# Shared-expert squared ReLU moved from the vector engine to the scalar engine, with the vector engine's Q/K splits and value write placed later in the slot schedule

A Trainium2 kernel in raw Bass, reviewed for correctness before it was run.

## The reference

~~~python
import numpy as np
import jax
import jax.numpy as jnp
def _softmax(x, axis=-1):
    return jax.nn.softmax(x, axis=axis)
def _gelu(x):
    return jax.nn.gelu(x, approximate=True)
def _silu(x):
    return jax.nn.silu(x)
def _sigmoid(x):
    return jax.nn.sigmoid(x)
def _layernorm(x, axis=-1, eps=1e-05):
    m = jnp.mean(x, axis=axis, keepdims=True)
    v = jnp.var(x, axis=axis, keepdims=True)
    return (x - m) / jnp.sqrt(v + eps)
def _scatter_add(tgt, idx, src, axis=0):
    return tgt.at[idx].add(src)
def _segment_sum(src, seg, n):
    return jax.ops.segment_sum(src, seg, n)
kernel_name = 'mk_prb_d1_jaxref_r8_855086'
def setup_inputs(seed: int=0):
    np.random.seed(seed)
    _w = jnp.asarray
    def _L0_attn_setup():
        import jax, jax.numpy as jnp
        import numpy as np
        DIM = 128
        NUM_HEADS = 16
        key = jax.random.key(seed)
        k_x, k_qw, k_qb, k_pw, k_pb = jax.random.split(key, 5)
        x = jax.random.normal(k_x, (2, 256, DIM), dtype=jnp.float32)
        s = 1.0 / np.sqrt(DIM)
        qkv_w = jax.random.uniform(k_qw, (3 * DIM, DIM), minval=-s, maxval=s, dtype=jnp.float32)
        qkv_b = jax.random.uniform(k_qb, (3 * DIM,), minval=-s, maxval=s, dtype=jnp.float32)
        proj_w = jax.random.uniform(k_pw, (DIM, DIM), minval=-s, maxval=s, dtype=jnp.float32)
        proj_b = jax.random.uniform(k_pb, (DIM,), minval=-s, maxval=s, dtype=jnp.float32)
        return {'x': x, 'qkv_w': qkv_w, 'qkv_b': qkv_b, 'proj_w': proj_w, 'proj_b': proj_b}
    _L0_attn_in = _L0_attn_setup()
    def _L0_ffn_setup():
        import jax, jax.numpy as jnp
        import numpy as np
        B, T, D, H, E, TOPK = (2, 256, 128, 512, 8, 2)
        def sq_relu(x):
            return jnp.square(jax.nn.relu(x))
        key = jax.random.key(seed)
        ks = jax.random.split(key, 6)
        s = 0.02
        return {'x': jax.random.normal(ks[0], (B, T, D), dtype=jnp.float32), 'W_router': jax.random.normal(ks[1], (D, E), dtype=jnp.float32) * s, 'W_up': jax.random.normal(ks[2], (E, D, H), dtype=jnp.float32) * s, 'W_down': jax.random.normal(ks[3], (E, H, D), dtype=jnp.float32) * s, 'W_sh_up': jax.random.normal(ks[4], (D, H), dtype=jnp.float32) * s, 'W_sh_down': jax.random.normal(ks[5], (H, D), dtype=jnp.float32) * s}
    _L0_ffn_in = _L0_ffn_setup()
    _d = {'L0_attn_x': _L0_attn_in['x'], 'L0_attn_qkv_w': _L0_attn_in['qkv_w'], 'L0_attn_qkv_b': _L0_attn_in['qkv_b'], 'L0_attn_proj_w': _L0_attn_in['proj_w'], 'L0_attn_proj_b': _L0_attn_in['proj_b'], 'L0_ffn_W_router': _L0_ffn_in['W_router'], 'L0_ffn_W_up': _L0_ffn_in['W_up'], 'L0_ffn_W_down': _L0_ffn_in['W_down'], 'L0_ffn_W_sh_up': _L0_ffn_in['W_sh_up'], 'L0_ffn_W_sh_down': _L0_ffn_in['W_sh_down']}
    _x0 = _d['L0_attn_x']
    _d['L0_attn_x'] = jax.random.normal(jax.random.fold_in(jax.random.key(seed), 1), (16, 256, 128), dtype=_x0.dtype)
    del _x0
    return _d
def reference(L0_attn_x, L0_attn_qkv_w, L0_attn_qkv_b, L0_attn_proj_w, L0_attn_proj_b, L0_ffn_W_router, L0_ffn_W_up, L0_ffn_W_down, L0_ffn_W_sh_up, L0_ffn_W_sh_down):
    def _L0_attn_ref(x, qkv_w, qkv_b, proj_w, proj_b):
        import jax, jax.numpy as jnp
        import numpy as np
        DIM = 128
        NUM_HEADS = 16
        B, N, C = x.shape
        H = NUM_HEADS
        D = C // H
        qkv = x @ qkv_w.T + qkv_b
        qkv = qkv.reshape(B, N, 3, H, D)
        q, k, v = (qkv[:, :, i].transpose(0, 2, 1, 3) for i in range(3))
        scale = D ** (-0.5)
        attn = jnp.einsum('bhnd,bhmd->bhnm', q, k) * scale
        attn = jax.nn.softmax(attn, axis=-1)
        out = jnp.einsum('bhnm,bhmd->bhnd', attn, v)
        out = out.transpose(0, 2, 1, 3).reshape(B, N, C)
        return out @ proj_w.T + proj_b
    def _L0_ffn_ref(x, W_router, W_up, W_down, W_sh_up, W_sh_down):
        import jax, jax.numpy as jnp
        import numpy as np
        B, T, D, H, E, TOPK = (2, 256, 128, 512, 8, 2)
        def sq_relu(x):
            return jnp.square(jax.nn.relu(x))
        Bb, Tt, Dd = x.shape
        x_flat = x.reshape(-1, Dd)
        N = x_flat.shape[0]
        logits = x_flat @ W_router
        probs = jax.nn.sigmoid(logits)
        topk_probs, topk_idx = jax.lax.top_k(probs, TOPK)
        topk_probs = topk_probs / (jnp.sum(topk_probs, axis=-1, keepdims=True) + 1e-06)
        combine = jnp.zeros((N, E), dtype=x.dtype).at[jnp.arange(N)[:, None], topk_idx].add(topk_probs)
        out = sq_relu(x_flat @ W_sh_up) @ W_sh_down
        for e in range(E):
            h = sq_relu(x_flat @ W_up[e])
            out = out + combine[:, e:e + 1] * (h @ W_down[e])
        return out.reshape(Bb, Tt, Dd)
    x = L0_attn_x
    xn = _layernorm(x, axis=-1)
    x = x + _L0_attn_ref(xn, L0_attn_qkv_w, L0_attn_qkv_b, L0_attn_proj_w, L0_attn_proj_b) + _L0_ffn_ref(xn, L0_ffn_W_router, L0_ffn_W_up, L0_ffn_W_down, L0_ffn_W_sh_up, L0_ffn_W_sh_down)
    return x
_drawn_inputs = setup_inputs
def setup_inputs(seed=0):
    import zlib
    import numpy as np
    out = dict(_drawn_inputs(seed))
    spreads = {}
    factors = {'L0_ffn_W_router': 3.229, 'L0_ffn_W_up': 3.105, 'L0_ffn_W_down': 2.84}
    for name, (base, spread) in spreads.items():
        noise = np.random.default_rng([zlib.crc32(name.encode()), seed]).standard_normal(out[name].shape)
        drawn = base * np.exp(spread * noise) if base else spread * noise
        out[name] = jnp.asarray(drawn.astype(out[name].dtype))
    for name, factor in factors.items():
        out[name] = (out[name] * factor).astype(out[name].dtype)
    return out
~~~

## The kernel before

This version passed the check below.

Parts that the change does not touch are left out, as marked.

~~~python
from contextlib import ExitStack
import concourse.bass as bass
from concourse import mybir
F32 = mybir.dt.float32
F32R = mybir.dt.float32r
I32 = mybir.dt.int32
ALU = mybir.AluOpType
ACT = mybir.ActivationFunctionType
AX_X = mybir.AxisListType.X
P = 128
B, T, D = 16, 256, 128
NH, HD = 16, 8
GROUPS, LANES = 4, 4
TT = T // P
TILES = B * TT
E, H = 8, 512
HC = H // P
FFNS = E + 1
SCALE = HD ** -0.5
EPS = 1e-5
SLOTS = 8
VW = HD + 1
CHUNK = 4
CHUNKS = TILES // CHUNK
PART = [8, 16, 24]
QLO, KLO = 1, 2
NU = 16
NC = 2
NT = TILES * 2 + E
PAIRS = NT // 2
LATE = FFNS - 4
ROUTED_AT = 6
FILL = {4: ("up", 0), 8: ("up", 1), 15: ("down", 0)}
PREPARE = {(-2, 5): 1, (-2, 6): 2, (-2, 7): 3, (-1, 0): 4, (-1, 2): 5, (-1, 4): 6, (-1, 6): 7}
FINAL = {13: ((12, 5),), 14: ((13, 5),), 15: ((14, 5),), 16: ((15, 5),)}
def build(nc, x, wqkvT, bqkv, wprojT, bproj, w_router, w_up, w_down, w_sup, w_sdown, slots, results, out):
    with ExitStack() as ctx:
        def sb(name, shape, dt=F32):
            return ctx.enter_context(nc.sbuf_tensor(name, shape, dt))
        def bank(name):
            return ctx.enter_context(nc.psum_tensor(name, [P, 512], F32))
        def sem(name):
            return ctx.enter_context(nc.semaphore(name))
        X = sb("X", [P, TILES, D])
# ... lines 45 to 59 left out
        BVP = sb("BVP", [P, 2 * D])
# ... lines 61 to 75 left out
        G = sb("G", [P, 2, 2 * TT, D])
# ... lines 77 to 83 left out
        V = sb("V", [P, 2, TT, NH * VW + 32 - VW + 1])
        PT = sb("PT", [P, 4, 512])
        Mx = sb("Mx", [P, 2, TT, LANES, 2])
        NM = sb("NM", [8, 2, T], F32R)
        OS = sb("OS", [P, 2, 2, T])
        rs = sb("rs", [P, 2, 2 * TT * LANES])
        AN = sb("AN", [P, TT, D])
        AT = sb("AT", [P, T])
        R = sb("R", [P, 2 * T])
        hT = sb("hT", [P, HC, T])
        rows = PT[0:1].rearrange("p a b -> p (a b)")
        sel = G[:, 0, 0:2, :]
        raw = (G[:, 1].rearrange("p a d -> p (a d)"), spare)
        rawsh = OS[:, 0].rearrange("p g t -> p (g t)")
        wst = G[:, 1].rearrange("p a d -> p (a d)")[:, 0:3 * D]
        xs = hT[:].rearrange("p c (k d) -> p (c k) d", d=D)
        rr = OS[:].rearrange("p n g t -> p n (g t)")
        hr = PT[:, 0:2, :].rearrange("p k (c m) -> p k c m", c=HC)
# ... lines 102 to 172 left out
        s_e = sem("s_e")
        s_t01 = sem("s_t01")
        s_t23 = sem("s_t23")
        s_nm = sem("s_nm")
        s_os = sem("s_os")
        s_at = sem("s_at")
        s_r = sem("s_r")
        s_mx = sem("s_mx")
        s_qk01 = sem("s_qk01")
        s_qk23 = sem("s_qk23")
        s_v = sem("s_v")
        s_rs = sem("s_rs")
        s_nrm = sem("s_nrm")
        s_up = sem("s_up")
        s_h = sem("s_h")
        s_dwn = sem("s_dwn")
        s_cmb = sem("s_cmb")
        s_res = sem("s_res")
# ... lines 191 to 194 left out
        s_out = sem("s_out")
        def wait(eng, s, n):
            if not (isinstance(n, int) and n <= 0):
                eng.wait_ge(s, n)
# ... lines 199 to 225 left out
        def chunk_at(b, j):
            return PREPARE.get((b, j)) if isinstance(b, int) else None
        def finals(b):
            first = (b - (ROUTED_AT + 1)) * 2
            return FINAL[b] if isinstance(b, int) else ((first, 5), (first + 1, 6))
        block = ctx.enter_context(nc.Block())
        @block.sync
        def _(sp):
# ... lines 234 to 260 left out
            def body(b, r, F, A, N, Q, S):
# ... lines 262 to 264 left out
                if N:
                    sp.wait_ge(s_qk23, 2 * (b + 1) + 1)
                    spread(1, 1 - r, s_qb23)
                    sp.wait_ge(s_nm, 2 * (b + 1) + 1)
                    maxima(0, 1 - r, s_nmA)
                if Q:
                    sp.wait_ge(s_qk01, 2 * (b + 2) + 1)
                    spread(0, r, s_qb01)
                if N:
# ... lines 274 to 317 left out
        def _(pool):
# ... lines 319 to 369 left out
                    pool.wait_ge(s_u[k], 16 * ((e + 1) // 2))
                    nc.gpsimd.tensor_copy(Uh[:, e, :], raw[k][:]).then_inc(s_uh, 1)
                    pool.wait_ge(s_uh, e + 1)
                    nc.gpsimd.tensor_tensor(Ul[:, e, :], raw[k][:], Uh[:, e, :].bitcast(F32),
                                            ALU.subtract).then_inc(s_ul, 1)
                    if e + 2 < FFNS:
                        pool.wait_ge(s_ul, e + 1)
                        load_upper(e + 2)
            def load_upper(e):
                k = (e - 1) % 2
                pool.dma_start(raw[k][:], w_up[e - 1]).then_inc(s_u[k], 16)
            pool.wait_ge(s_lo, 1)
            fetch(0, 0)
            fetch(1, 1)
            selectors()
            pool.wait_ge(s_ul, 1)
            load_upper(1)
            load_upper(2)
            pool.wait_ge(s_bias, 1)
            shares = {1: range(0, 2), 2: range(2, 10), 3: range(10, 18), 4: range(18, 26), 5: range(26, 32)}
            for b in range(B):
                add_bias(b, b % 2)
                if b + 2 < B:
                    pool.wait_ge(s_up, (b + 1) * NC)
                    if b < CHUNKS * 2 - 2 and b % 2 == 0:
                        pool.wait_ge(s_lo, b // 2 + 2)
                    fetch(b + 2, b % 2)
                if b == 0:
                    split_upper(range(1, 5))
                if b in shares:
                    if b == 1:
                        pool.wait_ge(s_pos, 2)
                        pool.wait_ge(s_zero, 32)
                    dispatch(shares[b])
                if b == 5:
                    split_upper(range(5, 7))
                if b == ROUTED_AT:
                    split_upper(range(7, 9))
                if b == ROUTED_AT + 1:
                    pool.wait_ge(s_yst[0], 8 * PAIRS)
                    pool.wait_ge(s_yst[1], 8 * PAIRS)
                if ROUTED_AT < b < 13:
                    collect(2 * b - 2 * (ROUTED_AT + 1))
                    collect(2 * b - 2 * (ROUTED_AT + 1) + 1)
                if b >= 13:
                    collect(b - 1)
            collect(B - 1)
        @block.scalar
        def _(act):
            def high_part(c):
                act.wait_ge(s_xnT, c + 1)
                nc.scalar.activation(xTh[:, 512 * c:512 * c + 512], tbank[c % 2][:], ACT.Copy).then_inc(s_hi, 1)
            def roots(k, t0, t1):
                act.wait_ge(s_stat, k)
                nc.scalar.activation(nrm[:, 1, t0:t1], nrm[:, 0, t0:t1], ACT.Sqrt).then_inc(s_sq, 1)
            roots(1, 0, 2 * CHUNK)
            high_part(0)
            roots(2, 2 * CHUNK, TILES)
            act.wait_ge(s_bias, 1)
            act.wait_ge(s_u0, 16)
            nc.scalar.activation(Uh[:, 0, :], rawsh, ACT.Copy).then_inc(s_uh, 1)
            def after(b):
                if b == -2:
                    act.wait_ge(s_zs, 1)
                    half = NT * P // 2
                    for k in range(2):
                        act.dma_start(slots[k * half:k * half + half].rearrange("(p t) d -> p t d", p=P),
                                      zeros[:].unsqueeze(1).to_broadcast([P, NT // 2, D])).then_inc(s_zero, 16)
                    for e in range(LATE - 1):
                        act.dma_start(Dn[:, e + 1], w_down[e].rearrange("(c p) d -> p c d", p=P)).then_inc(s_dn, 16)
                if b == -1:
                    act.wait_ge(s_lg, CHUNKS)
                    nc.scalar.activation(table(0).rearrange("p t e -> p (t e)"), obank[:, 0:TILES * E], ACT.Exp,
                                         scale=-1.0).then_inc(s_sig, 1)
            def ffn(b, k):
                if k in FILL and FILL[k][0] == "up":
                    n = FILL[k][1]
                    act.wait_ge(s_up, b * NC + n + 1)
                    wait(act, s_h, b * NC + n)
                    nc.scalar.activation(R[:], fbank[:], ACT.Relu).then_inc(s_r, 1)
            def partial(b, r, n, qk, produced, s_t, freed):
                act.wait_ge(produced, 2 * b + qk + 1)
                wait(act, freed[0], freed[1])
                for g in range(2):
                    ins = nc.scalar.activation(tmp[:, qk, g, :], pbank[:, g * T:g * T + T], ACT.Identity,
                                               bias=bias[:, 10 + 4 * qk + 2 * n + g:11 + 4 * qk + 2 * n + g],
                                               scale=bias[:, 8 + qk:9 + qk])
                ins.then_inc(s_t, 1)
            def keep_output(b, n):
                act.wait_ge(s_pv, b * 8 + 4 * n + 4)
                wait(act, s_tr, 2 * b + n - 1)
                nc.scalar.activation(OS[:, n], obank[:].rearrange("p (g q) -> p g q", g=2), ACT.Copy).then_inc(s_os, 1)
            def keep_maxima(b, n, loaded):
                act.wait_ge(s_mt, 2 * b + n + 1)
                wait(act, loaded, 64 * b)
                nc.scalar.activation(NM[:, n, :], wbank[0:8, 0:T], ACT.Copy).then_inc(s_nm, 1)
            def body(b, r, F, A, N, Q, S):
                for j in range(SLOTS):
                    for u in (2 * j, 2 * j + 1):
                        if A:
                            act.wait_ge(s_st, b * NU + u + 1)
                            wait(act, s_pv, b * 8 + j - 1)
                            nc.scalar.activation(PT[:, u % 4, :], tbank[u % 2][:], ACT.Exp, scale=SCALE).then_inc(s_e, 1)
                        if F and u == 2:
                            keep_output(b - 1, 1)
                        if A and u == 10:
                            keep_output(b, 0)
                    if N and j < 2:
                        partial(b + 1, 1 - r, 1, j, s_p23, s_t23, (s_qk01, 2 * (b + 1) + j + 1))
                    if Q and j in (4, 5):
                        partial(b + 2, r, 0, j - 4, s_p01, s_t01, (s_qk23, 2 * (b + 1) + j - 3))
                    if N:
                        ffn(b + 1, 2 * j)
                    if A and j == 0:
                        keep_maxima(b, 1, s_nmB)
                    if F and j == 3:
                        act.wait_ge(s_ant, b)
                        wait(act, s_y, b - 1)
                        nc.scalar.activation(AT[:], wbank[:, 0:T], ACT.Copy).then_inc(s_at, 1)
                    if N and j == 4:
                        keep_maxima(b + 1, 0, s_nmA)
                    if chunk_at(b, j):
                        high_part(chunk_at(b, j))
                    if N:
                        ffn(b + 1, 2 * j + 1)
            def step(p, i, c):
                if has(p + 1):
                    act.wait_ge(s_xt, p + 2)
                    nc.scalar.activation(xrh[:].rearrange("p k d -> p (k d)"), sbank[0][:, 0:2 * P],
                                         ACT.Copy).then_inc(s_xh, 1)
                if has(p):
                    for k in range(2):
                        act.wait_ge(s_ht, p * 2 + (k + 1))
                        nc.scalar.activation(hr[:, k].rearrange("p c m -> p (c m)"), (wbank, fbank)[k][:],
                                             ACT.Square).then_inc(s_hr, 1)
            batches(body, act, after=after, routed=lambda: steps(step, act))
        @block.vector
        def _(dve):
            chain = [0]
            def link(ins):
                chain[0] += 1
                ins.then_inc(s_dve, 1)
                dve.wait_ge(s_dve, chain[0])
            def statistics(t0, t1):
                for t in range(t0, t1):
                    nc.vector.bn_stats(st6[:, t, :], X[:, t, :]).then_inc(s_dve, 1)
                chain[0] += t1 - t0
                dve.wait_ge(s_dve, chain[0])
                for t in range(t0, t1):
                    nc.vector.bn_aggr(mv[:, t, :], st6[:, t, :]).then_inc(s_dve, 1)
                chain[0] += t1 - t0
                dve.wait_ge(s_dve, chain[0])
                nc.vector.tensor_scalar(nrm[:, 0, t0:t1], mv[:, t0:t1, 1], EPS, None, ALU.add).then_inc(s_stat, 1)
            def inverse_roots(k, t0, t1):
                dve.wait_ge(s_sq, k)
                v, y, z, w = (nrm[:, n, t0:t1] for n in range(4))
                link(nc.vector.reciprocal(z, y))
                link(nc.vector.tensor_tensor(w, z, z, ALU.mult))
                link(nc.vector.tensor_tensor(w, w, v, ALU.mult))
                link(nc.vector.tensor_scalar(w, w, -0.5, 1.5, ALU.mult, ALU.add))
                link(nc.vector.tensor_tensor(y, w, z, ALU.mult))
            def standardise(c):
                for t in range(CHUNK * c, CHUNK * c + CHUNK):
                    ins = nc.vector.tensor_scalar(X[:, t, :], X[:, t, :], mv[:, t, 0:1], nrm[:, 1, t:t + 1],
                                                  ALU.subtract, ALU.mult)
                ins.then_inc(s_xn, 1)
            def low_part(c):
# ... lines 537 to 579 left out
            for qk in range(2):
                nc.vector.tensor_scalar(bias[:, 10 + 4 * qk:14 + 4 * qk], bias[:, 4 * qk:4 * qk + 4],
                                        bias[:, 8 + qk:9 + qk], None, ALU.mult)
            nc.vector.tensor_copy(BVP[:], wbank[:, 128:384]).then_inc(s_bias, 1)
            inverse_roots(2, 2 * CHUNK, TILES)
# ... lines 585 to 591 left out
            def choose(j):
                p, work, rest = table(0), table(3), table(4)
                wt = wte[:].unsqueeze(1).to_broadcast([P, TILES, E])
                def best(k, src):
                    link(nc.vector.tensor_reduce(rm[:, k, :], src, AX_X, ALU.max))
                    link(nc.vector.tensor_tensor(work, src, bc(rm[:, k, :]), ALU.is_equal))
                    link(nc.vector.tensor_tensor(work, work, wt, ALU.mult))
                def first(k):
                    link(nc.vector.tensor_reduce(rm[:, 2, :], work, AX_X, ALU.max))
                    link(nc.vector.tensor_tensor(table(1 + k), work, bc(rm[:, 2, :]), ALU.is_equal))
                if j == 0:
                    for e in range(E):
                        nc.vector.memset(wte[:, e:e + 1], float(E - e))
                    dve.wait_ge(s_sig, 1)
                    link(nc.vector.tensor_scalar(p, p, 1.0, None, ALU.add))
                if j == 1:
                    link(nc.vector.reciprocal(p, p))
                if j == 2:
                    best(0, p)
                if j == 3:
                    first(0)
                if j == 4:
                    link(nc.vector.tensor_scalar(rest, table(1), -2.0, None, ALU.mult))
                    link(nc.vector.tensor_tensor(rest, rest, p, ALU.add))
                if j == 5:
                    best(1, rest)
                if j == 6:
                    first(1)
                    nc.vector.tensor_tensor(table(5), table(1), table(2), ALU.add).then_inc(s_M, 1)
                if j == 7:
                    link(nc.vector.tensor_tensor(rm[:, 2, :], rm[:, 0, :], rm[:, 1, :], ALU.add))
                    link(nc.vector.tensor_scalar(rm[:, 2, :], rm[:, 2, :], 1e-6, None, ALU.add))
                    link(nc.vector.reciprocal(rm[:, 3, :], rm[:, 2, :]))
                    for k in range(2):
                        link(nc.vector.tensor_tensor(rm[:, k, :], rm[:, k, :], rm[:, 3, :], ALU.mult))
            def place(j):
                before, total, spot = table(6), table(7), table(0)
                turns = [total, table(3), table(4)]
                half = TILES * E
                def sums(k):
                    a, o = turns[0 if k == 1 else 1 + k % 2], turns[2 - k % 2]
                    step = 1 << (k - 1)
                    nc.vector.tensor_copy(o[:, 0:step], a[:, 0:step])
                    link(nc.vector.tensor_tensor(o[:, step:], a[:, step:], a[:, 0:TILES - step], ALU.add))
                levels = TILES.bit_length() - 1
                upto = turns[2 - levels % 2]
                if j == 0:
                    dve.wait_ge(s_cnt, 1)
                    nc.vector.memset(cnt[:, 4, :], 0.0)
                    nc.vector.tensor_copy(before.rearrange("p t e -> p (t e)"), fbank[:, 0:half]).then_inc(s_cntr, 1)
                    nc.vector.tensor_copy(total.rearrange("p t e -> p (t e)"), fbank[:, half:2 * half]).then_inc(s_cntr, 1)
                    dve.wait_ge(s_cntr, 2)
                if j == 1:
                    for k in range(1, 1 + levels):
                        sums(k)
                if j == 2:
                    cmp = spot.rearrange("p t e -> p (t e)").rearrange("p (e t) -> p e t", e=E)
                    link(nc.vector.tensor_tensor(cmp, upto[:, TILES - 1, :].unsqueeze(2).to_broadcast([P, E, TILES]),
                                                 thr[:].unsqueeze(1).to_broadcast([P, E, TILES]), ALU.is_gt))
                    link(nc.vector.tensor_reduce(cnt[:, 0, :], cmp, AX_X, ALU.add))
                    for c in range(3):
                        step = 1 << c
                        nc.vector.tensor_copy(cnt[:, c + 1, 0:step], cnt[:, c, 0:step])
                        link(nc.vector.tensor_tensor(cnt[:, c + 1, step:], cnt[:, c, step:], cnt[:, c, 0:E - step], ALU.add))
                    link(nc.vector.tensor_scalar(cnt[:, 4, 1:E], ends[:, 0:E - 1], float(P), None, ALU.mult))
                if j == 3:
                    link(nc.vector.tensor_tensor(spot[:, 1:], before[:, 1:], upto[:, 0:TILES - 1], ALU.add))
                    link(nc.vector.tensor_copy(spot[:, 0:1], before[:, 0:1]))
                    link(nc.vector.tensor_tensor(spot, spot, cnt[:, 4, :].unsqueeze(1).to_broadcast([P, TILES, E]), ALU.add))
                if j in (3, 4):
                    k = j - 3
                    link(nc.vector.tensor_tensor(before, spot, table(1 + k), ALU.mult))
                    link(nc.vector.tensor_reduce(rm[:, 2, :], before, AX_X, ALU.add))
                    nc.vector.tensor_copy(pos[:, k, :], rm[:, 2, :]).then_inc(s_pos, 1)
                    dve.wait_ge(s_pos, k + 1)
                if j == 7:
                    nc.vector.memset(tex[:], 0.0).then_inc(s_tex, 1)
                    dve.wait_ge(s_tex, 1)
                    for e in range(E - 1):
                        link(nc.vector.scalar_tensor_tensor(out=tex[:], in0=tix[:], scalar=ends[0:1, e:e + 1],
                                                            in1=tex[:], op0=ALU.is_ge, op1=ALU.add))
                    nc.vector.tensor_scalar(texi[:], tex[:], 1.0, float(H), ALU.add, ALU.mult).then_inc(s_tex, 1)
            def ffn(b, k, q):
                if k not in FILL:
                    return
                kind, n = FILL[k]
                if kind == "up":
                    dve.wait_ge(s_r, b * NC + n + 1)
                    wait(dve, s_dwn, b)
                    nc.vector.tensor_tensor(hT[:, 2 * n:2 * n + 2, :].rearrange("p c m -> p (c m)"), R[:], R[:],
                                            ALU.mult).then_inc(s_h, 1)
                else:
                    dve.wait_ge(s_dwn, b + 1)
                    dve.wait_ge(s_xrb, b + 1)
                    y = xr[:, q, :]
                    nc.vector.tensor_tensor(y, fbank[:, 0:T], y, ALU.add).then_inc(s_cmb, 1)
            def split(b, r, n, qk, s_t, done):
                dve.wait_ge(s_t, 2 * b + qk + 1)
                if qk == 0:
                    wait(dve, (s_qb01, s_qb23)[n], 64 * b)
                for g in range(2):
                    dst = Qd[:, 2 * n + g, :] if qk == 0 else Kd[:, r, 2 * n + g, :]
                    ins = nc.vector.scalar_tensor_tensor(
                        out=dst, in0=pbank[:, g * T:g * T + T], scalar=bias[:, 4 * qk + 2 * n + g:4 * qk + 2 * n + g + 1],
                        in1=tmp[:, qk, g, :].bitcast(F32), op0=ALU.add, op1=ALU.subtract)
                ins.then_inc(done, 1)
            def normalise(b, n):
                dve.wait_ge(s_tr, 2 * b + n + 1)
                wait(dve, s_ant, b)
                m = wbank[:].rearrange("p (q h c) -> p q h c", q=TT, c=32)
                nc.vector.reciprocal(rs[:, n, :].rearrange("p (q h c) -> p q h c", q=TT, c=1), m[:, :, :, 8:9]).then_inc(s_rs, 1)
                dve.wait_ge(s_rs, 2 * b + n + 1)
                nc.vector.tensor_tensor(
                    AN[:, :, 64 * n:64 * n + 64].rearrange("p q (h d) -> p q h d", d=HD), m[:, :, :, 0:8],
                    rs[:, n, :].rearrange("p (q h) -> p q h", q=TT).unsqueeze(3).to_broadcast([P, TT, 8, HD]),
                    ALU.mult).then_inc(s_nrm, 1)
            def body(b, r, F, A, N, Q, S):
                for j in range(SLOTS):
                    if chunk_at(b, j):
                        prepare(chunk_at(b, j))
                    if at(b, 0):
                        choose(j)
                    if at(b, 1):
                        place(j)
                    for h in (2 * j, 2 * j + 1):
                        if N:
                            dve.wait_ge(s_s, (b + 1) * NU + h + 1)
                            wait(dve, s_mt, 2 * b + 1 + h // 8)
                            nc.vector.tensor_reduce(Mx[:, h // 8, :, h % 4, (h // 4) % 2],
                                                    sbank[h % 2][:].rearrange("p (q k) -> p q k", q=TT), AX_X, ALU.max,
                                                    negate=True).then_inc(s_mx, 1)
                    if N and j < 2:
                        split(b + 1, 1 - r, 1, j, s_t23, s_qk23)
                    if N and j == 2:
                        dve.wait_ge(s_vps, b + 2)
                        nc.vector.tensor_tensor(
                            V[:, 1 - r, :, 0:NH * VW].rearrange("p t (h c) -> p t h c", c=VW)[:, :, :, 0:HD],
                            pbank[:, 0:2 * D].rearrange("p (t h d) -> p t h d", t=TT, d=HD),
                            BVP[:, 0:D].rearrange("p (h d) -> p h d", d=HD).unsqueeze(1).to_broadcast([P, TT, NH, HD]),
                            ALU.add).then_inc(s_v, 1)
                    if Q and j in (4, 5):
                        split(b + 2, r, 0, j - 4, s_t01, s_qk01)
                    if N:
                        ffn(b + 1, 2 * j, 1 - r)
                    if F and j == 2:
                        normalise(b - 1, 1)
                    if F and j == 5:
                        dve.wait_ge(s_y, b)
                        dve.wait_ge(s_cmb, b)
                        dve.wait_ge(s_scat[1 - r], (b - 1 - (1 - r)) * 32 + 64)
                        nc.vector.tensor_tensor(Xf[:, bass.ds((b - 1) * TT * D, TT * D)], wbank[:, 0:T],
                                                xr[:, 1 - r, :], ALU.add).then_inc(s_res, 1)
                    if A and j == 6:
                        normalise(b, 0)
                    if S:
                        for c, place_ in finals(b):
                            if place_ == j:
                                finish(c, c % 2 if isinstance(c, int) else j - 5)
                    if N:
                        ffn(b + 1, 2 * j + 1, 1 - r)
            def finish(c, q):
                dve.wait_ge(s_res, c + 1)
                dve.wait_ge(s_G[q], (c // 2 + 1) * 64 if isinstance(c, int) else (c - (0, 1)[q]) * 32 + 64)
                for k in range(2):
                    for t in range(TT):
                        o = Xf[:, bass.ds((c * TT + t) * D, D)]
                        w = rm[:, k, bass.ds(c * TT + t, 1)]
                        ins = nc.vector.scalar_tensor_tensor(out=o, in0=G[:, q, k * TT + t, :], scalar=w, in1=o,
                                                             op0=ALU.mult, op1=ALU.add)
                        if k == 0:
                            ins.then_inc(s_f0, 1)
                    if k == 0:
                        dve.wait_ge(s_f0, (c + 1) * TT)
                ins.then_inc(s_fin, 1)
            def after(b):
                if b == -1:
                    low_part(CHUNKS - 1)
            def step(p, i, c):
                if has(p):
                    for k in range(2):
                        dve.wait_ge(s_hu, p * 2 + (k + 1))
                        nc.vector.tensor_scalar(rr[:, k, :], tbank[k][:], 0.0, None, ALU.max).then_inc(s_rr, 1)
                if has(p + 1):
                    dve.wait_ge(s_xh, p + 2)
                    nc.vector.tensor_tensor(xrl[:].rearrange("p k d -> p (k d)"), sbank[0][:, 0:2 * P],
                                            xrh[:].bitcast(F32).rearrange("p k d -> p (k d)"),
                                            ALU.subtract).then_inc(s_xl, 1)
                if has(p - 1):
                    r = (c - 1) % 2
                    dve.wait_ge(s_yd, p)
                    wait(dve, s_yst[r], i * 32 + (c - 1) // 2 * 16)
                    nc.vector.tensor_copy(ys[:, 2 * r:2 * r + 2, :].rearrange("p k d -> p (k d)"),
                                          pbank[:, 0:2 * D]).then_inc(s_ys, 1)
            batches(body, dve, after=after, routed=lambda: steps(step, dve))
        @block.tensor
        def _(pe):
            def three(o, lh, ll, rh, rl):
                nc.tensor.matmul(o, lh, rl, start=True, stop=False)
                nc.tensor.matmul(o, ll, rh, start=False, stop=False)
                return nc.tensor.matmul(o, lh, rh, start=False, stop=True)
            def transposed(c):
                pe.wait_ge(s_xn, c + 1)
                wait(pe, s_lo, c - 1)
                for t in range(CHUNK):
                    ins = nc.tensor.transpose(tbank[c % 2][:, t * P:t * P + P], X[:, CHUNK * c + t, :], ident[:])
                ins.then_inc(s_xnT, 1)
            def route(c):
                pe.wait_ge(s_lo, c + 1)
                for t in range(CHUNK * c, CHUNK * c + CHUNK):
                    cols = slice(t * P, t * P + P)
                    ins = three(obank[:, t * E:t * E + E], xTh[:, cols], xTl[:, cols], Wrh[:], Wrl[:])
                ins.then_inc(s_lg, 1)
            pe.wait_ge(s_id, 2)
            transposed(0)
            pe.wait_ge(s_rows, 1)
            one = rows[0:1, 1792:1793]
            for qk in range(2):
                for g in range(GROUPS):
                    a = 512 + 512 * qk + P * g
                    nc.tensor.matmul(wbank[:, 4 * qk + g:4 * qk + g + 1], rows[0:1, a:a + P], one, start=True, stop=True)
                a = 1536 + P * qk
                nc.tensor.matmul(wbank[:, 8 + qk:9 + qk], rows[0:1, a:a + P], one, start=True, stop=True)
# ... lines 814 to 824 left out
            def ffn(b, k, q):
                if k not in FILL:
                    return
                kind, n = FILL[k]
                if kind == "up":
                    wait(pe, s_r, b * NC + n)
                    if n == 0:
                        wait(pe, s_cmb, b)
                        if isinstance(b, int) and b == 2:
                            pe.wait_ge(s_cntr, 2)
# ... lines 835 to 837 left out
                    ins.then_inc(s_up, 1)
                else:
                    pe.wait_ge(s_h, b * NC + 2)
                    for t in range(TT):
                        for c in range(HC):
                            ins = nc.tensor.matmul(fbank[:, t * D:t * D + D], hT[:, c, t * P:t * P + P],
                                                   Dn[:, 0, c, :], start=c == 0, stop=c == HC - 1)
                    ins.then_inc(s_dwn, 1)
            def project(b, r, n, qk, done):
                wait(pe, s_xc, 2 * (b + 1))
                for g in range(2):
                    w = 2 * n + g
# ... lines 850 to 864 left out
            def values(b, j, r):
                g, kt = j // 2, j % 2
                pe.wait_ge(s_e, b * NU + 2 * j + 2)
                if j == 0:
                    pe.wait_ge(s_v, b + 1)
                    wait(pe, s_os, 2 * b)
                if j == 4:
                    pe.wait_ge(s_os, 2 * b + 1)
# ... lines 873 to 878 left out
            def body(b, r, F, A, N, Q, S):
                for j in range(SLOTS):
# ... lines 881 to 888 left out
                    if A:
# ... lines 890 to 893 left out
                        for u in (2 * j, 2 * j + 1):
                            g, kt, half = u // 4, (u // 2) % 2, u % 2
                            wait(pe, s_e, b * NU + u - 1)
                            nc.tensor.matmul(tbank[u % 2][:], Kd[:, r, g, kt * P:kt * P + P],
                                             Qb[:, r, g, 2 * half:2 * half + 2, :], start=True, stop=True).then_inc(s_st, 1)
                    for h in (2 * j, 2 * j + 1):
                        if N:
                            g, q = h // 4, h % 4
                            if h == 0:
                                pe.wait_ge(s_qk01, 2 * (b + 1) + 2)
                                pe.wait_ge(s_qb01, 64 * (b + 2))
                            if h == 8:
                                pe.wait_ge(s_qk23, 2 * (b + 1) + 2)
                                pe.wait_ge(s_qb23, 64 * (b + 2))
                            wait(pe, s_mx, (b + 1) * NU + h - 1)
                            for t in range(TT):
                                ins = nc.tensor.matmul(sbank[h % 2][:, t * T:t * T + T],
# ... lines 911 to 915 left out
                    if N and j == 0:
                        wait(pe, s_qk01, 2 * (b + 1) + 2)
                        project(b + 1, 1 - r, 1, 0, s_p23)
                    if N and j == 1:
                        pe.wait_ge(s_qk23, 2 * (b + 1) + 1)
                        project(b + 1, 1 - r, 1, 1, s_p23)
                    if N and j == 2:
                        pe.wait_ge(s_qk23, 2 * (b + 1) + 2)
                        for t in range(TT):
                            ins = three(pbank[:, t * D:t * D + D], xch[:, 1 - r, t * P:t * P + P],
# ... lines 926 to 931 left out
                    if Q and j == 5:
                        pe.wait_ge(s_qk01, 2 * (b + 2) + 1)
                        project(b + 2, r, 0, 1, s_p01)
                    if A and j == 0:
                        pe.wait_ge(s_nm, 2 * b + 1)
                        wait(pe, s_nrm, 2 * b - 1)
                        turn_max(b, 1)
                    if F and j == 2:
                        if A:
                            pe.wait_ge(s_nm, 2 * b + 2)
                        else:
                            pe.wait_ge(s_nrm, 2 * b - 1)
                        turn(b - 1, 1)
# ... lines 945 to 981 left out
            def step(p, i, c):
# ... lines 983 to 985 left out
                if has(p):
                    pe.wait_ge(s_xl, p + 1)
                    wait(pe, s_rr, p * 2)
                    for k in range(2):
                        cols = bass.ds(start(now[k]), H)
# ... lines 991 to 996 left out
                if has(p - 1):
                    wait(pe, s_ys, p - 1)
                    for k in range(2):
                        pe.wait_ge(s_hr, p * 2 + (k - 1))
# ... lines 1001 to 1014 left out
            def routed():
                pe.wait_ge(s_mx, (ROUTED_AT + 2) * NU)
                pe.wait_ge(s_e, (ROUTED_AT + 1) * NU)
                pe.wait_ge(s_qk01, 2 * (ROUTED_AT + 2) + 2)
                pe.wait_ge(s_nrm, 2 * ROUTED_AT + 1)
                pe.wait_ge(s_r, (ROUTED_AT + 2) * NC)
                pe.wait_ge(s_cmb, ROUTED_AT + 2)
                pe.wait_ge(s_tex, 2)
# ... lines 1023 to 1033 left out
def kernel(L0_attn_x, L0_attn_qkv_w, L0_attn_qkv_b, L0_attn_proj_w, L0_attn_proj_b, L0_ffn_W_router,
# ... lines 1035 to 1046 left out
    args = [nc.dram_tensor(n, a.shape, F32, kind="ExternalInput").ap() for n, a in arrays.items()]
    out = nc.dram_tensor("out_0", (B, T, D), F32, kind="ExternalOutput").ap()
    slots = nc.dram_tensor("slots", (NT * P, D), F32, kind="Internal").ap()
    results = nc.dram_tensor("results", (NT * P, D), F32, kind="Internal").ap()
# ... lines 1051 to 1053 left out
~~~

## The change

The scalar engine already produces `R = relu(fbank)`. It now also squares `R` into `hT`, which takes two [128, 512] multiplies per batch off the vector engine. The four `split` calls of a batch run one slot later, just after that slot's first maximum reduction, and the V write moves from slot 2 to slot 3. The vector engine then no longer waits at the end of a slot for a scalar-engine `partial` that has only just become possible.

~~~diff
--- before.py
+++ after.py
@@ -446,8 +446,12 @@
                     n = FILL[k][1]
                     act.wait_ge(s_up, b * NC + n + 1)
                     wait(act, s_h, b * NC + n)
                     nc.scalar.activation(R[:], fbank[:], ACT.Relu).then_inc(s_r, 1)
+                    act.wait_ge(s_r, b * NC + n + 1)
+                    wait(act, s_dwn, b)
+                    nc.scalar.activation(hT[:, 2 * n:2 * n + 2, :].rearrange("p c m -> p (c m)"), R[:],
+                                         ACT.Square).then_inc(s_h, 1)
             def partial(b, r, n, qk, produced, s_t, freed):
                 act.wait_ge(produced, 2 * b + qk + 1)
                 wait(act, freed[0], freed[1])
                 for g in range(2):
@@ -673,15 +677,9 @@
                     nc.vector.tensor_scalar(texi[:], tex[:], 1.0, float(H), ALU.add, ALU.mult).then_inc(s_tex, 1)
             def ffn(b, k, q):
                 if k not in FILL:
                     return
-                kind, n = FILL[k]
-                if kind == "up":
-                    dve.wait_ge(s_r, b * NC + n + 1)
-                    wait(dve, s_dwn, b)
-                    nc.vector.tensor_tensor(hT[:, 2 * n:2 * n + 2, :].rearrange("p c m -> p (c m)"), R[:], R[:],
-                                            ALU.mult).then_inc(s_h, 1)
-                else:
+                if FILL[k][0] == "down":
                     dve.wait_ge(s_dwn, b + 1)
                     dve.wait_ge(s_xrb, b + 1)
                     y = xr[:, q, :]
                     nc.vector.tensor_tensor(y, fbank[:, 0:T], y, ALU.add).then_inc(s_cmb, 1)
@@ -719,19 +717,19 @@
                             wait(dve, s_mt, 2 * b + 1 + h // 8)
                             nc.vector.tensor_reduce(Mx[:, h // 8, :, h % 4, (h // 4) % 2],
                                                     sbank[h % 2][:].rearrange("p (q k) -> p q k", q=TT), AX_X, ALU.max,
                                                     negate=True).then_inc(s_mx, 1)
-                    if N and j < 2:
-                        split(b + 1, 1 - r, 1, j, s_t23, s_qk23)
-                    if N and j == 2:
+                        if h == 2 * j and N and j in (1, 2):
+                            split(b + 1, 1 - r, 1, j - 1, s_t23, s_qk23)
+                        if h == 2 * j and Q and j in (5, 6):
+                            split(b + 2, r, 0, j - 5, s_t01, s_qk01)
+                    if N and j == 3:
                         dve.wait_ge(s_vps, b + 2)
                         nc.vector.tensor_tensor(
                             V[:, 1 - r, :, 0:NH * VW].rearrange("p t (h c) -> p t h c", c=VW)[:, :, :, 0:HD],
                             pbank[:, 0:2 * D].rearrange("p (t h d) -> p t h d", t=TT, d=HD),
                             BVP[:, 0:D].rearrange("p (h d) -> p h d", d=HD).unsqueeze(1).to_broadcast([P, TT, NH, HD]),
                             ALU.add).then_inc(s_v, 1)
-                    if Q and j in (4, 5):
-                        split(b + 2, r, 0, j - 4, s_t01, s_qk01)
                     if N:
                         ffn(b + 1, 2 * j, 1 - r)
                     if F and j == 2:
                         normalise(b - 1, 1)
~~~

## The check

The check is the build for the chip, then a run in the instruction-level simulator with its race detector on. The run must end, and the outputs must be finite and agree with the reference within bounds. The ways it can end:

A. it passes
B. a data race: two accesses to the same memory (SBUF, PSUM or DRAM) that nothing orders, a PSUM bank conflict among them
C. a semaphore race: a wait that different increments can meet, or an increment or clear that is not ordered with a wait and can change what the wait sees
D. deadlock or hang: instructions wait on each other for ever, whether the build finds the cycle, the simulator stops, or the run times out
E. NaN or inf turns up in an output or on the way
F. wrong values: finite, but they differ from the reference by more than the check allows
G. a read of memory that was never written or still holds another tile's data, or an access out of bounds
H. the build refuses the kernel: no space, an operand or instruction that the hardware rules do not allow, or a check of the builder such as low-precision accumulation
I. the chip stops the program with an error

## The review, before the run

Lines marked as left out are inferred from visible waits and counts.

**R.** The scalar engine is now its only visible writer and reader. The read after write is covered by `act.wait_ge(s_r, b * NC + n + 1)`, since program order alone is not relied on. The next Relu is held by `wait(act, s_h, b * NC + n)`, which now counts the engine's own earlier Square. For batch 0, n=0 the wait is zero and is skipped. For n=1 it needs 1, which Square n=0 gives.

**hT.** The writer changes engine, but its waits do not. `wait(act, s_dwn, b)` holds the write until the down projection of batch b-1 has read `hT`. That projection is at k=15 of the body before, and its `s_h` need was met at slot 4. The tensor engine still waits `s_h >= b * NC + 2`, with two increments per batch from one engine, so no foreign increment can meet a wait.

`hT` is also `xs` in the routed phase. There the scalar engine waits `s_xt` up to the last pair before its next `hT` write. Going in, `s_cmb >= ROUTED_AT + 2` on the tensor engine implies that every down projection is done.

**fbank.** The up projection's result in it is read by Relu only, and the next up projection waits `s_r`. The vector engine never read it for the square, so its lost `s_r` wait protected nothing there. Its other accesses have their own waits, among them `s_dwn`/`s_xrb` for its read of `fbank`, `s_s`/`s_mt`, `s_t`/`s_qb`, `s_vps`, `s_tr`/`s_ant`, `s_y`/`s_cmb`.

**Deadlock over the later splits (least trusted place).** Pair 23 in body b:
- The tensor engine ends slot 0 with project 0, and scalar slot 0 makes the partial.
- Vector slot 1 reduces h=2, then splits. h=2 and h=3 are issued before the tensor engine's slot-1 wait `s_qk23 >= 2(b+1)+1`. h=3 needs only the reductions of h=0 and h=1.
- Project 1, scalar partial 1 and vector slot 2 (h=4, then split) follow. h=4 and h=5 precede the tensor engine's wait for `2(b+1)+2`. h=5 needs h=3, which follows split 0 only.
- V then goes into `pbank`, and the vector engine consumes it in slot 3. `normalise(b-1, 1)` in slot 2 needs `turn`, which comes after the V matmuls and not after `s_v`.

Pair 01 works the same way. Project 0 ends slot 4, split follows h=10, and project 1 waits `s_qk01 >= 2(b+2)+1` at the end of slot 5. Split 1 follows h=12 in slot 6. The slot-4 projection must wait for `s_v`; that line is hidden, but slot 3 supplies it without needing slot 4.

**Prologue.** In body -2, N is false, but the Q split sits outside `if N`, so it runs. Vector slot 5 now does `prepare(1)` before split 0, and slot 6 does `prepare(2)` before split 1. A `prepare(c)` waiting for `high_part(c)` would close a cycle in slot 5. `after(-1)` running `low_part(CHUNKS - 1)` shows that prepare handles chunk c-1. Pool's `s_lo >= 1` before `fetch(0, 0)` shows that `low_part(0)` is already done. `prepare(2)` needs `high_part(1)` from scalar slot 5, which needs only split 0. Body -1 closes likewise: `prepare(7)` needs scalar slot 4.

**Buffers of the moved steps.**
- `tmp`: the `freed` waits still name the right splits. `s_qk01` of b+1 is complete by slot 6 of the body before.
- `pbank`: V and the other projects each wait for the preceding split, the slot-4 projection for `s_v`.
- `Kd[:, r, 0:2]`: rewritten in slot 6, after u 0..7 in slots 0–3, ordered through `s_p01` and `s_t01`.
- `Qd`: `s_qb01 >= 64 * (b+2)` is met by b+2 spreads.
- `V[:, 1 - r]`: its last readers are before `s_vps`.
- The routed entry wait `s_qk01 >= 18` is reached in slot 6 of body 6.

**Build and numerics.** Square without a bias is already used in the routed steps. Shapes are [128, 512] on both sides, in fp32. The skill's ScalarE table page gives square a budget of one ULP. Batch expressions in waits match those already in the dynamic bodies.

Chances: A 0.89, B 0.03, C 0.01, D 0.04, E 0.005, F 0.01, G 0.005, H 0.01, I 0.00.

Forecast: A

## The result

The version passed the check.

## Which parts matter

Each of these was run through the same check:

- the change without its part at lines 450 to 450 (from `def partial(b, r, n, qk, produced, s_t, freed):`) of the kernel before: deadlocked ("DeadlockException: Deadlock detected! / simulate(): machine quiescent with 51 timeline(s) still parked — deadlock: /   core 0 I-1214: parked on SemWait { wait: SyncWait { sync_type: semaphore, id: 191, ant_name: Some("s_h"), wait_mode: sem_ge_imm, wait_value: Some(1), wait_reg: None }, receive_overhead_ns: 8 }")
- the change without its part at lines 677 to 683 (from `kind, n = FILL[k]`) of the kernel before: failed with a data race ("RaceCondition: Single-core race (core 0) / WRITE(hT) without proper synchronization with prior op WRITE(hT) which is DVE instruction #154, but this WRITE is only synchronized with DVE instructions through #143. / Prior Instruction I-2703 : DVE TensorTensor wait:S[s_r]>=1 out=[dt.float32@hT_set:[[1024, 128], [1, 512]]] in=[dt.float32@R_set:[[512, 128], [1, 512]], dt.float32@R_set:[[512, 128], [1, 512]]] op=AluOpType.mult  update:S[s_h]++1")
- the change without its part at lines 723 to 725 (from `if N and j < 2:`) of the kernel before: deadlocked ("DeadlockException: Deadlock detected! / simulate(): machine quiescent with 23 timeline(s) still parked — deadlock: /   core 0 I-1179: parked on SemWait { wait: SyncWait { sync_type: semaphore, id: 174, ant_name: Some("s_p01"), wait_mode: sem_ge_imm, wait_value: Some(2), wait_reg: None }, receive_overhead_ns: 8 }")

## Why

**hT and s_h, the change of writer.** After the change the visible code signals `s_h` only from the scalar engine's Square. Two runs show that its two halves belong together.

With the Square left out, the run deadlocked on `s_h` at value 1. Of the visible waits, `pe.wait_ge(s_h, b * NC + 2)` asks for at least 2 in batch 0. Value 1 therefore fits `wait(act, s_h, b * NC + n)` with b=0, n=1. In code order the first Relu runs, the Square that should signal is missing, and the second Relu's wait is never met.

With the vector engine's multiply kept beside the Square, the run failed with a write-write race on `hT`. The prior instruction waits `s_r` >= 1, so it is the b=0, n=0 multiply. The message does not name the later writer. The Square fits, because its waits on `s_r` and `s_dwn` do not follow that multiply. `s_h` would also have counted twice there, so a count of 2 would no longer by itself mean that both halves of `hT` are written (not shown by that run).

With one writer, `wait(act, s_dwn, b)` keeps the write behind the previous batch's down projection. `pe.wait_ge(s_h, b * NC + 2)` keeps the next one behind both halves.

**R.** `act.wait_ge(s_r, b * NC + n + 1)` orders the Square after the Relu. `wait(act, s_h, b * NC + n)` orders the next Relu after that Square. Dropping the first would leave only program order on one engine, and dropping the second would do so between the two halves of batch 0 (not run).

**The Q/K splits one slot later.** For pair 23 in body b, the code order is:
- The tensor engine issues score products h=2 and h=3 in slot 1, then waits `s_qk23` for `2 * (b + 1) + 1`, then runs project 1, then issues h=4 and h=5.
- The vector engine reduces h=2, runs split 0, reduces h=3, reduces h=4, then runs split 1.

Split 0 stands behind h=2, which the tensor engine issues before its wait, so there is no cycle. One slot more would close one: split 0 would follow the reduction of h=4, while the tensor engine issues h=4 only after its wait for split 0 (not run). The margin is less than one slot.

Pair 01 has the same shape, with h=10 and h=12. The Q splits sit inside the `h` loop but outside `if N`, so they also run in body -2, where no reduction runs.

The third run bears on this only indirectly. It restored the old block for pair 23 and V, while the old Q splits stayed deleted, so nothing visible signalled `s_qk01`. It parked on `s_p01` at value 2. That fits the scalar engine's `partial` for batch 0, qk=1, in slot 5 of body -2. Project 1, which would signal it, stands behind the tensor engine's wait on `s_qk01` for 1. Nesting the new Q split under `if N` should strand batch 0 in the same way (not run).

**V.** In slot 2 the tensor engine waits for split 1, runs the V products and then `turn`. The vector engine runs split 1 before `normalise`, and V in slot 3. Neither waits on something later in the other's order.

**What the evidence does not settle.** No run isolates the later placement, the new waits on `s_r` and `s_dwn`, or the V move. The hidden lines for `s_v`, `s_vps` and the `xs` loads are covered only by the full version's pass.

## On a chip

The pass does not show that the chip's Square in `hT` agrees with the simulator bit for bit; the Trainium skill, "ScalarE: Activation LUTs", gives square a generation budget of 1 ULP and describes tables loaded in sets. Whether Square shares a set with Exp is not shown. If it does not, that page puts about 2.7 µs on each switch, which would be a cost and not a wrong result as long as the back end puts a load before each activation that needs one, as the page says it normally does.

## The review in hindsight

The forecast of A was right. The deciding step was placing both engines' work in code order: "h=2 and h=3 are issued before the tensor engine's slot-1 wait `s_qk23 >= 2(b+1)+1`". That closes the one suspicion with real weight. The prologue paragraph also saw that the Q split sits outside `if N`, and the third run shows what a missing Q split does in body -2.

There are two small flaws. The review did not say how thin the slot margin is: one more slot would put split 0 behind h=4 and close the cycle. It also credits the 1 ULP budget to the "ScalarE table page"; the figure stands on the LUT page, and the page on activation tables lists no budget for square.

## What to carry to other kernels

When a producer moves to another engine, move its write, its waits and its increment as one unit. The runs show a deadlock when the new writer is missing and a write-write race when the old one stays. When a step is moved within one engine's order, check every trip in which it must run, including prologue trips where neighbouring steps are switched off. A step deleted in one place and not added in the other starves the engines that wait on its semaphore.
